# Adaptive-LayerNorm transformer block: multi-query attention and top-two mixture of experts

A Trainium2 kernel in raw Bass, and a series of changes to it. Each change is traced through the code, then its result is given.

The kernel runs as a sequence of blocks: conditioning and LayerNorm statistics, projections, attention, router, token sorting, experts and final mix, with batches or tiles alternating between two buffers. In attention, units of four heads are numbered `i * GP + m`; tensor computes trial scores two units ahead in banks 4 and 5, vector reduces them to `neg_max`, and tensor transposes that so that gpsimd can split it and sync can write it into `Q` as a shift. Scores go to banks 0 to 3, scalar exponentiates them into `P`, and tensor accumulates values in banks 6 and 7, from which vector normalizes. Each engine has its own program, and explicit semaphores, most of them counted from `START`, order the buffers and banks between engines. The expert block gathers rows by indirect DMA, runs two matmuls with a Gelu between them, and scatters the results.

## The inputs

The reference program's inputs, by name, type and shape:

~~~text
L0_attn_x: float32 [8, 512, 128]
L0_attn_Wq: float32 [128, 128]
L0_attn_Wk: float32 [8, 128]
L0_attn_Wv: float32 [8, 128]
L0_ffn_router_w: float32 [8, 128]
L0_ffn_w1: float32 [8, 512, 128]
L0_ffn_b1: float32 [8, 512]
L0_ffn_w2: float32 [8, 128, 512]
L0_ffn_b2: float32 [8, 128]
L0_c: float32 [8, 128]
L0_wmod: float32 [128, 768]
~~~

## The kernel

This version passes the check below. Parts that the changes do not touch are left out, as marked.

~~~python
import concourse.bass as bass
from concourse import mybir
from contextlib import ExitStack
FP32 = mybir.dt.float32
BF16 = mybir.dt.bfloat16
I32 = mybir.dt.int32
ALU = mybir.AluOpType
ACT = mybir.ActivationFunctionType
AX = mybir.AxisListType
B, S, D = 8, 512, 128
NH, DK = 16, 8
T = S // 128
NT = B * T
E, F = 8, 512
FC = F // 128
TS = 256
NST = (2 * B * S + E * (TS - 1)) // TS
ROWS = NST * TS // 128
G = 4
NG = NH // G
SCALE = DK ** -0.5
EPS = 1e-5
QUAD = 32
CONSTS = 4 * 128 + E + NT + 3
START = 64
SEMAPHORES = """
# ... lines 27 to 34 left out
FROM_ZERO = "gathered0 gathered1 scattered0 scattered1 out_stored0 out_stored1"
# ... lines 36 to 44 left out
def split_in_three(own, whole, rest, part):
# ... lines 46 to 48 left out
    own.link(own.eng.tensor_tensor(part[2], rest, part[1], ALU.subtract))
def pipeline(eng, count, stages):
    most = max(ahead for _, ahead in stages)
    for t in range(-most, 0):
        for stage, ahead in stages:
            if 0 <= t + ahead < count:
                stage(t + ahead, (t + ahead) % 2)
    turns = (count - most) // 2
    with eng.Fori(0, turns) as i:
        for p in (0, 1):
            for stage, ahead in stages:
                stage(i * 2 + (p + ahead), (p + ahead) % 2)
    for t in range(2 * turns, count):
        for stage, ahead in stages:
            if t + ahead < count:
                stage(t + ahead, (t + ahead) % 2)
def adaln_block(nc, x, wq_t, wk_t, wv_t, router_t, w1_t, b1_t, w2_t, b2, c_t, wmod, constants, shift_rows, out):
    q_parts = nc.dram_tensor("q_parts", (B, 3, D, S), BF16, kind="Internal").ap()
    k_parts = nc.dram_tensor("k_parts", (B, 3 * DK, S), BF16, kind="Internal").ap()
    v_cols = nc.dram_tensor("v_cols", (B, 128, T * QUAD), FP32, kind="Internal").ap()
    h_rows = nc.dram_tensor("h_rows", (B * S, D), FP32, kind="Internal").ap()
    y_rows = nc.dram_tensor("y_rows", (2 * B * S + NST * TS, D), FP32, kind="Internal").ap()
    out_rows = out.rearrange("b s d -> (b s) d")
    ctx = ExitStack()
    with ctx:
        def sb(name, shape, dt=FP32):
            return ctx.enter_context(nc.sbuf_tensor(name, shape, dt))
        semaphores = {name: ctx.enter_context(nc.semaphore(name)) for name in (SEMAPHORES + FROM_ZERO).split()}
        sem = semaphores.get
        X = sb("X", [128, NT, D])
# ... lines 79 to 100 left out
        GA, SB, CB, GB = range(4)
        eps = sb("eps", [128, 1])
        zero = sb("zero", [128, 1])
        ps = ctx.enter_context(nc.psum_tensor("ps", [128, 8 * 512], FP32))
        def bank(n, count=1):
            return ps[:, 512 * n:512 * (n + count)]
        Q = [sb(f"Q{p}", [128, NH, S], BF16) for p in (0, 1)]
        KM = [sb(f"KM{p}", [128, S], BF16) for p in (0, 1)]
        KS = [sb(f"KS{p}", [128, S], BF16) for p in (0, 1)]
        ln_stats = sb("ln_stats", [128, NT, 6])
        XC = 4
        LOADED = 5 * 16
# ... lines 113 to 118 left out
        ROW_ORDER = list(range(1, B)) + [0]
        def one(tensor, n):
            return tensor[:, bass.ds(n, 1), :].rearrange("p a d -> p (a d)")
        def row_stats(eng, stats, b):
            for t in range(T):
                eng.bn_stats(one(stats, b * T + t), one(X, b * T + t)).then_inc(stat_own, 1)
        def variances(own, stats, mean, var, tmp):
            even, odd = stats[:, :, 1], stats[:, :, 4]
            own.link(own.eng.tensor_tensor(tmp[:], even, odd, ALU.subtract))
            own.link(own.eng.tensor_tensor(mean[:], even, odd, ALU.add))
            own.link(own.eng.tensor_scalar(mean[:], mean[:], 0.5, None, ALU.mult))
            own.link(own.eng.tensor_tensor(tmp[:], tmp[:], tmp[:], ALU.mult))
            own.link(own.eng.tensor_tensor(var[:], stats[:, :, 2], stats[:, :, 5], ALU.add))
            own.link(own.eng.tensor_scalar(var[:], var[:], 1.0 / D, None, ALU.mult))
            own.link(own.eng.scalar_tensor_tensor(var[:], tmp[:], 0.25, var[:], ALU.mult, ALU.add))
# ... lines 134 to 138 left out
            def _(eng):
                eng.dma_start(cT[:], c_t).then_inc(c_loaded, 16)
                eng.dma_start(wm[:], wmod).then_inc(c_loaded, 16)
                eng.dma_start(consts[:], constants).then_inc(loaded, 16)
                eng.dma_start(wq[:], wq_t).then_inc(loaded, 16)
                eng.dma_start(wk[:], wk_t).then_inc(loaded, 16)
                eng.dma_start(wv[:], wv_t).then_inc(loaded, 16)
                eng.dma_start(rw[:], router_t).then_inc(loaded, 16)
            @block.scalar
            def _(eng):
                rows = x.rearrange("b (t p) d -> p (b t) d", p=128)
                for c, arrived in enumerate(x_arrived):
                    these = slice(c * NT // XC, (c + 1) * NT // XC)
                    eng.dma_start(X[:, these, :], rows[:, these, :]).then_inc(arrived, 16)
            @block.vector
            def _(eng):
                start(eng, 0, 3)
            @block.gpsimd
            def _(eng):
                start(eng, 1, 3)
            @block.tensor
            def _(eng):
                start(eng, 2, 3)
        ln_mean, ln_rstd, ln_tmp = (sb(n, [128, NT]) for n in ("ln_mean", "ln_rstd", "ln_tmp"))
        with nc.Block() as block:
            @block.sync
            def _(eng):
                eng.wait_ge(op_set, START + 2)
                for p in (0, 1):
                    for blk in range(3):
                        eng.dma_start(KS[p][QUAD * blk + 24:QUAD * blk + 32, :], shift_rows).then_inc(ones_loaded, 16)
                eng.wait_ge(x_arrived[-1], START + 16)
                eng.dma_start(W1[:, :, 0:F], w1_t).then_inc(experts_loaded, 16)
                eng.dma_start(W1[:, :, F:], b1_t).then_inc(experts_loaded, 16)
                eng.dma_start(W2[:], w2_t).then_inc(experts_loaded, 16)
                eng.dma_start(b2_row[:].rearrange("p e d -> p (e d)"), b2.rearrange("e d -> (e d)").partition_broadcast(128)).then_inc(experts_loaded, 16)
            @block.gpsimd
            def _(eng):
                for operand in (KS[0], KS[1], KM[0], KM[1], Q[0], Q[1]):
                    eng.memset(operand[:].bitcast(I32), 0).then_inc(op_set, 1)
            @block.scalar
            def _(eng):
                eng.wait_ge(c_loaded, START + 32)
                eng.wait_ge(const_set, START + 2)
                nc.scalar.activation(silu_den[:], cT[:], ACT.Exp, bias=zero[:], scale=-1.0).then_inc(silu_exp, 1)
                for n, b in enumerate(ROW_ORDER):
                    eng.wait_ge(row_done, START + n + 1)
                    nc.scalar.copy(mod_row[:, b, :, :].rearrange("p k d -> p (k d)"), bank(b)).then_inc(row_out, 1)
                eng.wait_ge(var_done, START + 7)
                nc.scalar.activation(ln_rstd[:], ln_rstd[:], ACT.Sqrt, bias=eps[:]).then_inc(std_done, 1)
            @block.vector
            def _(eng):
# ... lines 191 to 198 left out
                eng.wait_ge(loaded, START + LOADED)
                eng.tensor_copy(ident_b[:], ident).then_inc(dve_own, 1)
                eng.tensor_copy(line_b[:], line).then_inc(dve_own, 1)
                eng.wait_ge(col_done, START + 1)
                eng.tensor_copy(mod_col[:, 1, :], bank(0)[:, 0:B]).then_inc(col_out, 1)
                eng.tensor_scalar(mod_col[:, 0, :], bank(0)[:, B:2 * B], 1.0, None, ALU.add).then_inc(col_out, 1)
                for c, arrived in enumerate(x_arrived):
                    eng.wait_ge(arrived, START + 16)
                    for n in range(c * NT // XC, (c + 1) * NT // XC):
                        eng.bn_stats(ln_stats[:, n, :], X[:, n, :]).then_inc(stat_own, 1)
                eng.wait_ge(stat_own, START + NT)
                variances(Chain(eng, var_done), ln_stats, ln_mean, ln_rstd, ln_tmp)
# ... lines 211 to 213 left out
            def _(eng):
                eng.wait_ge(c_loaded, START + 32)
                eng.wait_ge(silu_done, START + 1)
                eng.matmul(bank(0)[:, 0:B], wm[:, 0:D], siluT[:], start=True, stop=True)
                eng.matmul(bank(0)[:, B:2 * B], wm[:, D:2 * D], siluT[:], start=True, stop=True).then_inc(col_done, 1)
                for b in ROW_ORDER:
                    if b == 0:
                        eng.wait_ge(col_out, START + 2)
                    eng.matmul(bank(b), silu_wide[:, b, :], wm[:, 2 * D:6 * D], start=True, stop=True).then_inc(row_done, 1)
        with ExitStack() as c1:
            def sb1(name, shape, dt=FP32):
                return c1.enter_context(nc.sbuf_tensor(name, shape, dt))
# ... lines 226 to 233 left out
            def projected(p, n):
                return bank(4 * p + 1 + n)[0:(D, DK)[n], :]
            with nc.Block() as block:
# ... lines 237 to 244 left out
                    def normalize(b, p):
                        eng.wait_ge(xT_done, START + b - 1)
                        for t in range(T):
                            eng.tensor_scalar(xn[p][:, t, :], one(X, b * T + t), ln_mean[:, bass.ds(b * T + t, 1)],
                                              ln_rstd[:, bass.ds(b * T + t, 1)], ALU.subtract, ALU.mult).then_inc(xn_done, 1)
# ... lines 250 to 277 left out
                def _(eng):
                    def lo(b, p):
                        for n in (0, 1):
                            eng.wait_ge(mid_done, START + b * 2 + n + 1)
                            eng.tensor_tensor(parts[p][0:(D, DK)[n], n, 2, :], rest[p][0:(D, DK)[n], n, :],
                                              parts[p][0:(D, DK)[n], n, 1, :], ALU.subtract).then_inc(lo_done, 1)
                    pipeline(eng, B, [(lo, 0)])
                @block.tensor
                def _(eng):
# ... lines 287 to 292 left out
                    def project(b, p):
# ... lines 294 to 301 left out
                        ins.then_inc(proj_done, 1)
                    pipeline(eng, B, [(turn_rows, 1), (project, 0)])
                @block.sync
                def _(eng):
                    def store(b, p):
                        eng.wait_ge(v_copied, START + b + 1)
                        eng.dma_start(v_cols[bass.ds(b, 1), :, :].rearrange("a p c -> (a p) c"),
                                      vcol[p][:].rearrange("p t c -> p (t c)")).then_inc(stored[p], 16)
                        eng.wait_ge(lo_done, START + (b + 1) * 2)
                        eng.dma_start(q_parts[bass.ds(b, 1), :, :, :].rearrange("a i p t -> p (a i) t"),
                                      parts[p][:, 0, :, :]).then_inc(stored[p], 16)
                        eng.dma_start(k_parts[bass.ds(b, 1), :, :].rearrange("a (i p) t -> p (a i) t", p=DK),
                                      parts[p][0:DK, 1, :, :]).then_inc(stored[p], 16)
                    pipeline(eng, B, [(store, 0)])
                    eng.wait_ge(ones_loaded, START + 6 * 16)
                    for p in (0, 1):
                        eng.wait_ge(stored[p], START + B // 2 * 48)
        with ExitStack() as c2:
            def sb2(name, shape, dt=FP32):
                return c2.enter_context(nc.sbuf_tensor(name, shape, dt))
            V = [sb2(f"V{p}", [128, T, QUAD]) for p in (0, 1)]
            P = [sb2(f"P{p}", [128, G, S]) for p in (0, 1)]
            neg_max = [sb2(f"neg_max{p}", [128, G * T]) for p in (0, 1)]
            neg_max_T = [sb2(f"neg_max_T{p}", [G * T, 128]) for p in (0, 1)]
            max_rest = [sb2(f"max_rest{p}", [G * T, 128]) for p in (0, 1)]
            max_parts = [sb2(f"max_parts{p}", [G * T, 3, 128], BF16) for p in (0, 1)]
# ... lines 328 to 331 left out
            RING = G * T
            X1_OPS = T + 1
            GP = 2 * NG
            LOADS = 9 + 3 + 3 + 1
            max_ring, ring_used, max_T, max_T_out, score_done, exp_done, pv_done, att_out, att_T, att_norm, recip_done = (
                sem(n) for n in ("max_ring", "ring_used", "max_T", "max_T_out", "score_done", "exp_done", "pv_done", "att_out",
                                 "att_T", "att_norm", "recip_done"))
            max_split, x1_own, guard_own = sem("max_split"), sem("x1_own"), sem("guard_own")
            batch_loaded = [sem(f"batch_loaded{p}") for p in (0, 1)]
            shift_loaded = [sem(f"shift_loaded{p}") for p in (0, 1)]
            with nc.Block() as block:
                @block.sync
                def _(eng):
# ... lines 345 to 357 left out
                    def shift(n_split, m):
                        p, h = (m // NG) % 2, (m % NG) * G
                        eng.wait_ge(max_split, START + n_split)
                        for blk in range(3):
                            at = QUAD * blk + 24
                            eng.dma_start(Q[p][at:at + 1, h:h + G, :], max_parts[m % 2][:, blk, :]).then_inc(shift_loaded[m % 2], 16)
                    def turn(i, last):
                        for m in range(GP):
                            if not (last and m == GP - 1):
                                shift((i * GP + m + 2) * 4, m + 1)
                            if m == NG and not last:
                                eng.wait_ge(pv_done, START + i * (GP * T) + NG * T)
                                load(i * 2 + 2, 0)
                            if m == GP - 1 and not last:
                                eng.wait_ge(pv_done, START + (i + 1) * (GP * T))
                                load(i * 2 + 3, 1)
                    load(0, 0)
                    load(1, 1)
                    shift(4, 0)
                    with eng.Fori(0, B // 2 - 1) as i:
                        turn(i, False)
                    turn(B // 2 - 1, True)
                @block.tensor
                def _(eng):
                    def maximum(unit, m, s, j):
                        eng.wait_ge(ring_used, START + unit - 1)
                        eng.matmul(bank(4 + j % 2), Q[(m // NG) % 2][:, (m % NG) * G + j, 128 * s:128 * (s + 1)],
                                   KM[(m // NG) % 2][:], start=True, stop=True).then_inc(max_ring, 1)
                    def turn_maxima(n, m):
                        eng.wait_ge(ring_used, START + (n + 1) * RING)
                        eng.wait_ge(att_norm, START + n - 1)
                        eng.transpose(bank(6 + m % 2)[0:G * T, 0:128], neg_max[m % 2][:], ident).then_inc(max_T, 1)
                    def scores(i, m, s, u):
                        p = (m // NG) % 2
                        if s == 0 and u == 0:
                            eng.wait_ge(shift_loaded[m % 2], START + (i * (GP // 2) + m // 2 + 1) * 48)
                        eng.wait_ge(exp_done, START + i * (GP * T * 2) + (m * T + s) * 2 + u - 1)
                        for j in range(2):
                            ins = eng.matmul(bank(2 * u + j), KS[p][:, 128 * s:128 * (s + 1)], Q[p][:, (m % NG) * G + 2 * u + j, :],
                                             start=True, stop=True)
                        ins.then_inc(score_done, 1)
                    def values(i, m, s, heads):
                        if heads[0] == 0:
                            eng.wait_ge(exp_done, START + i * (GP * T * 2) + (m * T + s) * 2 + 2)
                            if s == 0:
                                eng.wait_ge(max_T_out, START + i * GP + m + 1)
                        for j in heads:
                            ins = eng.matmul(bank(6 + m % 2)[QUAD * j:QUAD * (j + 1), :], V[(m // NG) % 2][:, s, :], P[s % 2][:, j, :],
                                             start=(s == 0), stop=(s == T - 1), tile_position=(0, QUAD * j))
                        if heads[-1] == G - 1:
                            ins.then_inc(pv_done, 1)
                    def back(i, m):
                        eng.wait_ge(att_out, START + i * GP + m + 1)
                        for t in range(T):
                            ins = eng.transpose(bank(6 + m % 2)[:, 128 * t:128 * (t + 1)], att_u[m % 2][:, 128 * t:128 * (t + 1)],
                                                ident)
                        ins.then_inc(att_T, 1)
                    def values_before(i, m, s, heads):
                        if s > 0:
                            values(i, m, s - 1, heads)
                        elif m > 0:
                            values(i, m - 1, T - 1, heads)
                    def turn(i, last):
                        for m in range(GP):
                            for s in range(T):
                                ahead = not (last and m >= GP - 2)
                                if ahead and m == NG - 2 and s == 0:
                                    eng.wait_ge(batch_loaded[1], START + (i + 1) * (16 * LOADS))
                                if ahead and m == GP - 2 and s == 0:
                                    eng.wait_ge(batch_loaded[0], START + (i + 2) * (16 * LOADS))
                                for j in range(G):
                                    if ahead:
                                        maximum((i * GP + m + 2) * RING + s * G + j, m + 2, s, j)
                                    if j % 2 == 0:
                                        scores(i, m, s, j // 2)
                                    else:
                                        values_before(i, m, s, (j - 1, j))
                                if s == 1 and m > 0:
                                    back(i, m - 1)
                                if s == 2 and not (last and m == GP - 1):
                                    turn_maxima(i * GP + m + 1, m + 1)
                        values(i, GP - 1, T - 1, range(G))
                        back(i, GP - 1)
                    eng.wait_ge(batch_loaded[0], START + 16 * LOADS)
                    for n in range(G * T):
                        maximum(n, 0, n // G, n % G)
                    turn_maxima(0, 0)
                    for n in range(G * T):
                        maximum(RING + n, 1, n // G, n % G)
                    with eng.Fori(0, B // 2 - 1) as i:
                        turn(i, False)
                    turn(B // 2 - 1, True)
                @block.scalar
                def _(eng):
                    def out_of_bank(i, m):
                        eng.wait_ge(pv_done, START + i * (GP * T) + (m + 1) * T)
                        nc.scalar.copy(att_u[m % 2][:], bank(6 + m % 2)).then_inc(att_out, 1)
                    def turn(i):
                        for m in range(GP):
                            for s in range(T):
                                eng.wait_ge(pv_done, START + i * (GP * T) + m * T + s - 1)
                                for u in range(2):
                                    eng.wait_ge(score_done, START + i * (GP * T * 2) + (m * T + s) * 2 + u + 1)
                                    nc.scalar.activation(P[s % 2][:, 2 * u:2 * u + 2, :],
                                                         bank(2 * u, 2).rearrange("p (j t) -> p j t", j=2),
                                                         ACT.Exp, bias=zero[:], scale=SCALE).then_inc(exp_done, 1)
                                if s == 0 and m > 0:
                                    out_of_bank(i, m - 1)
                        out_of_bank(i, GP - 1)
                    nc.scalar.preload_act_table(ACT.Exp)
                    with eng.Fori(0, B // 2) as i:
                        turn(i)
                @block.vector
                def _(eng):
                    def maxima(n, m, s, heads):
                        for j in heads:
                            eng.wait_ge(max_ring, START + n * RING + s * G + j + 1)
                            if s == 0 and j == 0:
                                eng.wait_ge(max_T, START + n - 1)
                            eng.tensor_reduce(neg_max[m % 2][:, j * T + s:j * T + s + 1], bank(4 + j % 2),
                                              AX.X, ALU.max, negate=True).then_inc(ring_used, 1)
                    def turn_maxima(n, m):
                        eng.wait_ge(max_T, START + n + 1)
                        eng.wait_ge(max_split, START + (n - 1) * 4)
                        eng.tensor_copy(neg_max_T[m % 2][:], bank(6 + m % 2)[0:G * T, 0:128]).then_inc(max_T_out, 1)
                    def normalize(i, m):
                        p, g = m // NG, m % NG
                        sums = bank(6 + m % 2).rearrange("p (t j c) -> p t j c", t=T, j=G)
                        eng.wait_ge(att_T, START + i * GP + m + 1)
                        eng.reciprocal(recip[m % 2][:], sums[:, :, :, DK]).then_inc(recip_done, 1)
                        eng.wait_ge(recip_done, START + i * GP + m + 1)
                        if g == 0:
                            eng.wait_ge(x1_own, START + (i * 2 + p - 1) * X1_OPS)
                        eng.tensor_tensor(att[p][:, :, g * G * DK:(g + 1) * G * DK].rearrange("p t (j d) -> p t j d", j=G),
                                          sums[:, :, :, 0:DK],
                                          recip[m % 2][:, :, :, None].to_broadcast([128, T, G, DK]), ALU.mult).then_inc(att_norm, 1)
                    def turn(i, last):
                        for m in range(GP):
                            for s in range(T):
                                ahead = not (last and m >= GP - 2)
                                if ahead:
                                    maxima(i * GP + m + 2, m + 2, s, (0, 1))
                                if s == 2 and m > 0:
                                    normalize(i, m - 1)
                                if s == 3 and not (last and m == GP - 1):
                                    turn_maxima(i * GP + m + 1, m + 1)
                                if ahead:
                                    maxima(i * GP + m + 2, m + 2, s, (2, 3))
                        normalize(i, GP - 1)
                    for s in range(T):
                        maxima(0, 0, s, range(G))
                    turn_maxima(0, 0)
                    for s in range(T):
                        maxima(1, 1, s, range(G))
                    with eng.Fori(0, B // 2 - 1) as i:
                        turn(i, False)
                    turn(B // 2 - 1, True)
                @block.gpsimd
                def _(eng):
                    def guard(g):
                        own = Chain(eng, guard_own, guarded[0])
                        own.link(eng.tensor_scalar(sign, g, 0.0, 2.0, ALU.is_ge, ALU.mult))
                        own.link(eng.tensor_scalar(sign, sign, -1.0, None, ALU.add))
# ... lines 521 to 524 left out
                    def split(n, m):
                        p = m % 2
                        own = Chain(eng, max_split, n * 4, passed)
                        eng.wait_ge(max_T_out, START + n + 1)
                        eng.wait_ge(shift_loaded[p], START + (n - p) * 24)
                        eng.sem_inc(passed, 1)
                        split_in_three(own, neg_max_T[p][:], max_rest[p][:], [max_parts[p][:, part, :] for part in range(3)])
                    def add(i, p):
                        b = i * 2 + p
                        own = Chain(eng, x1_own, b * X1_OPS)
                        eng.wait_ge(att_norm, START + i * GP + (p + 1) * NG)
                        for t in range(T):
                            ga = mod_row[:, bass.ds(b, 1), GA, :].rearrange("p a d -> p (a d)")
# ... lines 538 to 541 left out
                        eng.wait_ge(x1_own, START + (b + 1) * X1_OPS)
                    def turn(i, last):
                        for m in range(GP):
                            if not (last and m == GP - 1):
                                split(i * GP + m + 1, m + 1)
                            if m == NG:
                                add(i, 0)
                        add(i, 1)
                    guarded, sign = [0], gated[:, 0:4, :]
                    for kind in (GA, GB):
                        for half in range(0, B, 4):
                            guard(mod_row[:, half:half + 4, kind, :])
                    cb = mod_row[:, :, CB, :]
                    Chain(eng, guard_own, guarded[0]).link(eng.tensor_scalar(cb, cb, 1.0, None, ALU.add))
                    split(0, 0)
                    with eng.Fori(0, B // 2 - 1) as i:
                        turn(i, False)
                    turn(B // 2 - 1, True)
        logits = sb("logits", [128, NT, E])
        with ExitStack() as c3:
            def sb3(name, shape, dt=FP32):
                return c3.enter_context(nc.sbuf_tensor(name, shape, dt))
            stats = sb3("r_stats", [128, NT, 6])
            mean, rstd, tmp = (sb3(n, [128, NT]) for n in ("r_mean", "r_rstd", "r_tmp"))
            xn = [sb3(f"r_xn{p}", [128, T, D]) for p in (0, 1)]
            hn = [sb3(f"r_hn{p}", [128, T, D]) for p in (0, 1)]
            hT = [sb3(f"r_hT{p}", [D, S]) for p in (0, 1)]
            var2_done, rstd2_own, std2_done, xn2_done, xn_used, h2T_done, h2T_out, logit_done, logit_out = (
                sem(n) for n in ("var2_done", "rstd2_own", "std2_done", "xn2_done", "xn_used", "h2T_done", "h2T_out", "logit_done", "logit_out"))
            h_stored = [sem(f"h_stored{p}") for p in (0, 1)]
            with nc.Block() as block:
                @block.vector
                def _(eng):
                    with eng.Fori(0, B) as b:
                        row_stats(eng, stats, b)
                    eng.wait_ge(stat_own, START + 2 * NT)
                    variances(Chain(eng, var2_done), stats, mean, rstd, tmp)
                    eng.wait_ge(std2_done, START + 1)
                    eng.reciprocal(rstd[:], rstd[:]).then_inc(rstd2_own, 1)
                    eng.wait_ge(rstd2_own, START + 1)
                    def normalize(b, p):
                        eng.wait_ge(xn_used, START + b - 1)
                        for t in range(T):
                            eng.tensor_scalar(xn[p][:, t, :], one(X, b * T + t), mean[:, bass.ds(b * T + t, 1)],
                                              rstd[:, bass.ds(b * T + t, 1)], ALU.subtract, ALU.mult).then_inc(xn2_done, 1)
                        eng.wait_ge(xn2_done, START + b * (T + 1) + T)
                        cb = mod_row[:, bass.ds(b, 1), CB, :].to_broadcast([128, T, D])
                        eng.tensor_tensor(xn[p][:], xn[p][:], cb, ALU.mult).then_inc(xn2_done, 1)
                    def out_of_bank(b, p):
                        eng.wait_ge(logit_done, START + b + 1)
                        eng.tensor_copy(logits[:, bass.ds(b * T, T), :],
                                        bank(4 * p + 1)[:, 0:T * E].rearrange("p (t e) -> p t e", t=T)).then_inc(logit_out, 1)
                    pipeline(eng, B, [(normalize, 2), (out_of_bank, 0)])
                @block.gpsimd
                def _(eng):
                    def batch(b, p):
                        sbias = mod_row[:, bass.ds(b, 1), SB, :].to_broadcast([128, T, D])
                        eng.wait_ge(xn2_done, START + (b + 1) * (T + 1))
                        eng.wait_ge(h2T_done, START + b - 1)
                        eng.wait_ge(h_stored[p], START + (b - p) * 8)
                        eng.tensor_tensor(hn[p][:], xn[p][:], sbias, ALU.add).then_inc(xn_used, 1)
                    pipeline(eng, B, [(batch, 0)])
                @block.sync
                def _(eng):
                    def batch(b, p):
                        eng.wait_ge(xn_used, START + b + 1)
                        eng.dma_start(h_rows[bass.ds(b * S, S), :].rearrange("(t p) d -> p t d", p=128), hn[p][:]).then_inc(h_stored[p], 16)
                    pipeline(eng, B, [(batch, 0)])
                    for p in (0, 1):
                        eng.wait_ge(h_stored[p], START + B // 2 * 16)
                @block.scalar
                def _(eng):
                    def batch(b, p):
                        eng.wait_ge(h2T_done, START + b + 1)
                        eng.wait_ge(logit_done, START + b - 1)
                        nc.scalar.copy(hT[p][:], bank(4 * p)).then_inc(h2T_out, 1)
                    eng.wait_ge(var2_done, START + 7)
                    nc.scalar.activation(rstd[:], rstd[:], ACT.Sqrt, bias=eps[:]).then_inc(std2_done, 1)
                    pipeline(eng, B, [(batch, 0)])
                @block.tensor
                def _(eng):
                    def turn_rows(b, p):
                        eng.wait_ge(xn_used, START + b + 1)
                        eng.wait_ge(h2T_out, START + b - 1)
                        for t in range(T):
                            ins = eng.transpose(bank(4 * p)[:, 128 * t:128 * (t + 1)], hn[p][:, t, :], ident)
                        ins.then_inc(h2T_done, 1)
                    def route(b, p):
# ... lines 630 to 634 left out
                        ins.then_inc(logit_done, 1)
                    pipeline(eng, B, [(turn_rows, 1), (route, 0)])
        weight = sb("weight", [128, NT, 2])
        from_row = sb("from_row", [128, ROWS], I32)
        to_row = sb("to_row", [128, ROWS], I32)
        tile_expert = sb("tile_expert", [1, NST], I32)
        with ExitStack() as c4:
            def sb4(name, shape, dt=FP32):
                return c4.enter_context(nc.sbuf_tensor(name, shape, dt))
# ... lines 644 to 657 left out
            base = sb4("base", [128, E])
            beyond = sb4("beyond", [1, NST, E])
            expert_f = sb4("expert_f", [1, NST])
            place = sb4("place", [128, NT, 2])
            place_i = sb4("place_i", [128, NT, 2], I32)
# ... lines 663 to 674 left out
            with nc.Block() as block:
                @block.vector
                def _(eng):
# ... lines 678 to 716 left out
                    def marks(t, p):
                        eng.wait_ge(marks_used, START + (t - 1) * 2)
                        for n in range(2):
# ... lines 720 to 723 left out
                            eng.tensor_scalar(by_high[p][n][:, 1, :], line_b[:, 0:ROWS], hi, rest_of[:, n:n + 1],
                                              ALU.is_equal, ALU.mult).then_inc(marks_made, 1)
                    pipeline(eng, NT, [(marks, 0)])
                    eng.wait_ge(marks_used, START + NT * 2)
                    sums = bank(2)[:, 0:2 * ROWS].rearrange("p (a k) -> p a k", a=2)
# ... lines 729 to 736 left out
                    own.link(eng.tensor_scalar(from_row[:], from_row[:], 1, None, ALU.logical_shift_right))
                    own.link(eng.tensor_tensor(beyond[:], tile_number[0:1, :, None].to_broadcast([1, NST, E]),
                                               tiles_to[0:1, None, :].to_broadcast([1, NST, E]), ALU.is_ge))
                    own.link(eng.tensor_reduce(expert_f[:], beyond[:], AX.X, ALU.add))
                    own.link(eng.tensor_scalar(expert_f[:], expert_f[:], float(E - 1), None, ALU.min))
                    own.link(eng.tensor_copy(tile_expert[:], expert_f[:]))
                @block.scalar
                def _(eng):
                    eng.wait_ge(gap_done, START + 1)
                    nc.scalar.activation(share[:], gap[:], ACT.Exp, bias=zero[:]).then_inc(share_done, 1)
                @block.tensor
                def _(eng):
# ... lines 749 to 752 left out
                    def add_marks(t, p, first=False, final=False):
                        for n in range(2):
                            eng.wait_ge(marks_made, START + t * 6 + 3 * n + 3)
                            eng.matmul(bank(2)[:, 0:2 * ROWS], is_low[p][n][:], by_high[p][n][:].rearrange("p a k -> p (a k)"),
                                       start=first and n == 0, stop=final and n == 1).then_inc(marks_used, 1)
                    add_marks(0, 0, first=True)
                    add_marks(1, 1)
                    with eng.Fori(1, NT // 2 - 1) as i:
                        add_marks(i * 2, 0)
                        add_marks(i * 2 + 1, 1)
                    add_marks(NT - 2, 0)
                    add_marks(NT - 1, 1, final=True)
        with ExitStack() as c5:
            def sb5(name, shape, dt=FP32):
                return c5.enter_context(nc.sbuf_tensor(name, shape, dt))
            HALVES = TS // 128
# ... lines 769 to 783 left out
            with nc.Block() as block:
                @block.gpsimd
                def _(eng):
                    def gather(t, p):
                        eng.wait_ge(from_ready, START + t + 1)
                        eng.wait_ge(xsT_done, START + t - 1)
                        eng.sem_inc(passed, 1)
                        for a in range(HALVES):
                            eng.indirect_dma_start(xs[p][:, a, :], None, h_rows,
                                                   bass.IndirectOffsetOnAxis(ap=from_now[p][:, a:a + 1], axis=0)).then_inc(gathered[p], 16)
                    def scatter(t, p):
                        eng.wait_ge(y_out, START + (t + 1) * 2)
                        eng.sem_inc(passed, 1)
                        for a in range(HALVES):
                            eng.indirect_dma_start(y_rows, bass.IndirectOffsetOnAxis(ap=to_now[p][:, a:a + 1], axis=0),
                                                   ys[p][:, a, :], None).then_inc(scattered[p], 16)
                    pipeline(eng, NST, [(scatter, 0), (gather, 4)])
                    eng.wait_ge(scattered[0], (NST + 1) // 2 * (16 * HALVES))
                    eng.wait_ge(scattered[1], NST // 2 * (16 * HALVES))
                @block.vector
                def _(eng):
                    def where_from(t, p):
                        eng.wait_ge(xsT_done, START + t - 1)
                        eng.tensor_copy(from_now[p][:], from_row[:, bass.ds(t * HALVES, HALVES)]).then_inc(from_ready, 1)
                    def weights(t, p):
                        e = expert_of(eng, t)
                        eng.wait_ge(up_done, START + (t - 1) * 2)
                        eng.wait_ge(gelu_done, START + (t - 1) * FC)
                        eng.tensor_copy(w1_now[p][:], one(W1, e)).then_inc(w_copied, 1)
                    def transposed(t, p):
                        eng.wait_ge(xsT_done, START + t + 1)
                        eng.wait_ge(up_done, START + (t - 1) * 2)
                        eng.tensor_copy(xsT[p][:], bank(4 + p)[:, 0:TS]).then_inc(xsT_out, 1)
                    def results(t, p):
# ... lines 818 to 821 left out
                        eng.tensor_tensor(ys[p][:], bank(6 + p)[:, 0:HALVES * D].rearrange("q (a d) -> q a d", a=HALVES),
                                          b2_row[:, bass.ds(e, 1), :].to_broadcast([128, HALVES, D]), ALU.add).then_inc(y_out, 1)
                    pipeline(eng, NST, [(where_from, 4), (transposed, 2), (weights, 1), (results, 0)])
                @block.scalar
                def _(eng):
                    def gelu(t, p):
                        eng.wait_ge(down_done, START + t - 1)
                        for c in range(FC):
                            eng.wait_ge(up_done, START + t * 2 + c // 2 + 1)
                            nc.scalar.activation(hid[p][:, c, :], up_bank(p, c), ACT.Gelu,
                                                 bias=w1_now[p][:, F + c:F + c + 1]).then_inc(gelu_done, 1)
                    nc.scalar.preload_act_table(ACT.Gelu)
                    pipeline(eng, NST, [(gelu, 0)])
                @block.tensor
                def _(eng):
                    def turn_rows(t, p):
                        eng.wait_ge(gathered[p], (t - p + 2) * (8 * HALVES))
                        eng.wait_ge(xsT_out, START + t - 1)
                        for a in range(HALVES):
                            ins = eng.transpose(bank(4 + p)[:, 128 * a:128 * (a + 1)], xs[p][:, a, :], ident)
                        ins.then_inc(xsT_done, 1)
                    def up(t, p):
# ... lines 844 to 850 left out
                    def down(t, p):
# ... lines 852 to 859 left out
                        ins.then_inc(down_done, 1)
                    pipeline(eng, NST, [(turn_rows, 2), (up, 1), (down, 0)])
        with ExitStack() as c6:
            def sb6(name, shape, dt=FP32):
                return c6.enter_context(nc.sbuf_tensor(name, shape, dt))
# ... lines 865 to 870 left out
            MIX_OPS = T + 2
            with nc.Block() as block:
                @block.sync
                def _(eng):
                    def load(b, p):
                        eng.wait_ge(mix_own, START + (b - 1) * MIX_OPS)
                        eng.dma_start(y[p][:], y_rows[bass.ds(b * (2 * S), 2 * S), :].rearrange("(t p n) d -> p t n d", p=128, n=2)
                                      ).then_inc(y_loaded[p], 16)
                    pipeline(eng, B, [(load, 0)])
                @block.scalar
                def _(eng):
                    def batch(b, p):
                        eng.wait_ge(y_loaded[p], START + (b - p + 2) * 8)
                        eng.wait_ge(mix_own, START + (b - 1) * MIX_OPS)
                        for t in range(T):
                            nc.scalar.activation(first[p][:, t, :], y[p][:, t, 0, :], ACT.Copy,
                                                 scale=one(weight, b * T + t)[:, 0:1]).then_inc(first_done, 1)
                    pipeline(eng, B, [(batch, 0)])
                @block.vector
                def _(eng):
                    def mix(b, p):
                        eng.wait_ge(first_done, START + (b + 1) * T)
                        eng.wait_ge(out_stored[p], (b - p) * 8)
                        for t in range(T):
                            eng.scalar_tensor_tensor(res[p][:, t, :], y[p][:, t, 1, :], one(weight, b * T + t)[:, 1:2],
                                                     first[p][:, t, :], ALU.mult, ALU.add).then_inc(mix_own, 1)
                        eng.wait_ge(mix_own, START + b * MIX_OPS + T)
                        gb = mod_row[:, bass.ds(b, 1), GB, :].to_broadcast([128, T, D])
                        eng.tensor_tensor(res[p][:], res[p][:], gb, ALU.mult).then_inc(mix_own, 1)
                        eng.wait_ge(mix_own, START + b * MIX_OPS + T + 1)
                        eng.tensor_tensor(res[p][:], res[p][:], X[:, bass.ds(b * T, T), :], ALU.add).then_inc(mix_own, 1)
                    pipeline(eng, B, [(mix, 0)])
                @block.gpsimd
                def _(eng):
                    def store(b, p):
                        eng.wait_ge(mix_own, START + (b + 1) * MIX_OPS)
                        eng.dma_start(out_rows[bass.ds(b * S, S), :].rearrange("(t p) d -> p t d", p=128), res[p][:]).then_inc(out_stored[p], 16)
                    pipeline(eng, B, [(store, 0)])
                    for p in (0, 1):
                        eng.wait_ge(out_stored[p], B // 2 * 16)
def kernel(L0_attn_x, L0_attn_Wq, L0_attn_Wk, L0_attn_Wv, L0_ffn_router_w, L0_ffn_w1, L0_ffn_b1, L0_ffn_w2, L0_ffn_b2,
# ... lines 912 to 946 left out
    args = [nc.dram_tensor(name, a.shape, mybir.dt.from_np(a.dtype), kind="ExternalInput").ap() for name, a in arrays.items()]
    out = nc.dram_tensor("out", (B, S, D), FP32, kind="ExternalOutput").ap()
# ... lines 949 to 952 left out
~~~

## The check

Each version is built for the chip and then run in the instruction-level simulator with its race detector on. The run must end, and the outputs must be finite and agree with the reference within bounds. A version can fail by a data race (a PSUM bank conflict among them), a semaphore race, a deadlock, NaN or inf, wrong values, a read of memory that it has not written, or a refusal by the build. The simulator fills memory that was never written with NaN and refuses most reads of bytes that still belong to an earlier tile.

## Change 1, to the kernel above

~~~diff
--- before.py
+++ after.py
@@ -499,7 +499,7 @@
                                     maxima(i * GP + m + 2, m + 2, s, (0, 1))
                                 if s == 2 and m > 0:
                                     normalize(i, m - 1)
-                                if s == 3 and not (last and m == GP - 1):
+                                if s == 0 and not (last and m == GP - 1):
                                     turn_maxima(i * GP + m + 1, m + 1)
                                 if ahead:
                                     maxima(i * GP + m + 2, m + 2, s, (2, 3))
~~~

The vector engine's call of `turn_maxima` in the attention turn moves from step `s == 3` to step `s == 0`, between the two calls of `maxima`. Two things are to be checked: whether each `neg_max_T[m % 2]` is overwritten only after `max_split` shows its last reader done, and whether the `max_T` count awaited there can be reached without any `ring_used` or `att_norm` increment that vector issues later.

The chain of `split(n, m)` starts at `max_split` count `n * 4`, so split `n - 2`, the previous reader of `neg_max_T[m % 2]`, ends at `(n - 1) * 4`. The copy still follows `eng.wait_ge(max_split, START + (n - 1) * 4)`, so the overwrite is ordered.

The prologues leave `ring_used` at START+32 and `max_T` at START+1. At `m = 0`, `s = 0` vector runs `maxima(2, 2, 0, (0, 1))`, which brings `ring_used` to START+34, and then `turn_maxima(1, 1)` waits for `max_T` START+2.

That increment belongs to tensor's `turn_maxima(1, 1)`, called at `s == 2` behind `maximum` for units 32 to 43. Its `att_norm` wait is only START+0, but each `maximum` waits `ring_used` START+`unit - 1`. Units 34 and 35 need 33 and 34 and pass. Unit 36, at `s = 1`, `j = 0`, needs START+35. The 35th increment is the first reduce of `maxima(2, 2, 0, (2, 3))`, which vector issues after `turn_maxima`. Tensor waits for that reduce and vector waits for the transpose behind unit 36, so neither moves.

Verdict: it deadlocks.

Result: the version deadlocked.

~~~text
DeadlockException: Deadlock detected!
simulate(): machine quiescent with 8 timeline(s) still parked — deadlock:
  Core 0: PE waits for DVE, DVE waits for PE.
  The program has branches, so an instruction said to be still to come may never run.
  Core 0: PE is stuck at I-1217 (Matmult, kernel.py:384): ring_used (Sem111) is 98 and must be >= 99. DVE I-3435 (TensorReduce, kernel.py:477) adds 1 on each pass of its loop, and DVE is stuck in that loop at I-6995; 223 more instructions would add to it.
  Core 0: DVE is stuck at I-6995 (FusedRegOps, just before kernel.py:482): max_T (Sem112) is 65 and must be >= 66. PE I-1283 (Matmult, kernel.py:389) would add 1, but comes 37 instructions after I-1217, where PE is stuck; 14 more instructions would add to it.
[cut]
~~~

## Change 2, to the kernel above

~~~diff
--- before.py
+++ after.py
@@ -385,13 +385,15 @@
                                    KM[(m // NG) % 2][:], start=True, stop=True).then_inc(max_ring, 1)
                     def turn_maxima(n, m):
                         eng.wait_ge(ring_used, START + (n + 1) * RING)
-                        eng.wait_ge(att_norm, START + n - 1)
-                        eng.transpose(bank(6 + m % 2)[0:G * T, 0:128], neg_max[m % 2][:], ident).then_inc(max_T, 1)
-                    def scores(i, m, s, u):
+                        eng.wait_ge(exp_done, START + (n - 1) * (2 * T))
+                        eng.transpose(bank(3)[0:G * T, 0:128], neg_max[m % 2][:], ident).then_inc(max_T, 1)
+                    def scores(i, m, s, u, turned):
                         p = (m // NG) % 2
                         if s == 0 and u == 0:
                             eng.wait_ge(shift_loaded[m % 2], START + (i * (GP // 2) + m // 2 + 1) * 48)
                         eng.wait_ge(exp_done, START + i * (GP * T * 2) + (m * T + s) * 2 + u - 1)
+                        if s == 0 and u == 1 and turned:
+                            eng.wait_ge(max_T_out, START + i * GP + m + 2)
                         for j in range(2):
                             ins = eng.matmul(bank(2 * u + j), KS[p][:, 128 * s:128 * (s + 1)], Q[p][:, (m % NG) * G + 2 * u + j, :],
                                              start=True, stop=True)
@@ -400,7 +402,7 @@
                         if heads[0] == 0:
                             eng.wait_ge(exp_done, START + i * (GP * T * 2) + (m * T + s) * 2 + 2)
                             if s == 0:
-                                eng.wait_ge(max_T_out, START + i * GP + m + 1)
+                                eng.wait_ge(att_norm, START + i * GP + m - 1)
                         for j in heads:
                             ins = eng.matmul(bank(6 + m % 2)[QUAD * j:QUAD * (j + 1), :], V[(m // NG) % 2][:, s, :], P[s % 2][:, j, :],
                                              start=(s == 0), stop=(s == T - 1), tile_position=(0, QUAD * j))
@@ -429,13 +431,13 @@
                                     if ahead:
                                         maximum((i * GP + m + 2) * RING + s * G + j, m + 2, s, j)
                                     if j % 2 == 0:
-                                        scores(i, m, s, j // 2)
+                                        scores(i, m, s, j // 2, not (last and m == GP - 1))
                                     else:
                                         values_before(i, m, s, (j - 1, j))
+                                    if s == 0 and j == 1 and not (last and m == GP - 1):
+                                        turn_maxima(i * GP + m + 1, m + 1)
                                 if s == 1 and m > 0:
                                     back(i, m - 1)
-                                if s == 2 and not (last and m == GP - 1):
-                                    turn_maxima(i * GP + m + 1, m + 1)
                         values(i, GP - 1, T - 1, range(G))
                         back(i, GP - 1)
                     eng.wait_ge(batch_loaded[0], START + 16 * LOADS)
@@ -479,7 +481,7 @@
                     def turn_maxima(n, m):
                         eng.wait_ge(max_T, START + n + 1)
                         eng.wait_ge(max_split, START + (n - 1) * 4)
-                        eng.tensor_copy(neg_max_T[m % 2][:], bank(6 + m % 2)[0:G * T, 0:128]).then_inc(max_T_out, 1)
+                        eng.tensor_copy(neg_max_T[m % 2][:], bank(3)[0:G * T, 0:128]).then_inc(max_T_out, 1)
                     def normalize(i, m):
                         p, g = m // NG, m % NG
                         sums = bank(6 + m % 2).rearrange("p (t j c) -> p t j c", t=T, j=G)
~~~

The transpose of the maxima moves to `bank(3)` and, on the tensor engine, to step `s == 0`, with the waits of `turn_maxima`, `scores` and `values` changed to match. Two things are to be checked: whether the `max_T_out` count awaited in `scores` can be reached without matmuls that tensor issues after that wait, and whether `bank(3)` has been read by its last exponential before the transpose writes it.

At `m = 0`, `s = 0` tensor issues `maximum` for units 32 and 33, then `turn_maxima(1, 1)`, which lifts `max_T` to START+2, then `maximum` for unit 34. `scores` with `u = 1` follows and waits for `max_T_out` START+2, while the prologue's copy has given only START+1.

The second copy is vector's `turn_maxima(1, 1)`, still under `if s == 3`. In front of it stand all of vector's `maxima` for `s = 0` to 2 and half of those for `s = 3`. At `s = 0` heads 0, 1 and 2 find `max_ring` START+33, 34 and 35. Head 3 needs START+36, which `maximum` for unit 35 adds at `j = 3`, after the waiting `scores`. Tensor waits for vector's copy, and vector waits for tensor's next `maximum`; the circle is closed.

For `bank(3)`, each unit has `2 * T` = 8 exponentials. `eng.wait_ge(exp_done, START + (n - 1) * (2 * T))` covers every unit up to `n - 2`, including the last read of `bank(3)` before the transpose, so that place holds.

Verdict: it deadlocks.

Result: the version deadlocked.

~~~text
DeadlockException: Deadlock detected!
simulate(): machine quiescent with 11 timeline(s) still parked — deadlock:
  Core 0: PE waits for DVE, DVE waits for PE.
  The program has branches, so an instruction said to be still to come may never run.
  Core 0: PE is stuck at I-1218 (Matmult, kernel.py:398): max_T_out (Sem113) is 65 and must be >= 66. DVE I-3549 (TensorCopy, kernel.py:484) would add 1, but comes 23 instructions after I-3500, where DVE is stuck; 14 more instructions would add to it.
  Core 0: DVE is stuck at I-3500 (TensorReduce, kernel.py:479): max_ring (Sem110) is 99 and must be >= 100. PE I-1180 (Matmult, kernel.py:384) adds 1 on each pass of its loop, and PE is stuck in that loop at I-1218; 223 more instructions would add to it.
[cut]
~~~

## Change 3, to the kernel above

~~~diff
--- before.py
+++ after.py
@@ -385,13 +385,15 @@
                                    KM[(m // NG) % 2][:], start=True, stop=True).then_inc(max_ring, 1)
                     def turn_maxima(n, m):
                         eng.wait_ge(ring_used, START + (n + 1) * RING)
-                        eng.wait_ge(att_norm, START + n - 1)
-                        eng.transpose(bank(6 + m % 2)[0:G * T, 0:128], neg_max[m % 2][:], ident).then_inc(max_T, 1)
-                    def scores(i, m, s, u):
+                        eng.wait_ge(exp_done, START + (n - 1) * (2 * T))
+                        eng.transpose(bank(3)[0:G * T, 0:128], neg_max[m % 2][:], ident).then_inc(max_T, 1)
+                    def scores(i, m, s, u, turned):
                         p = (m // NG) % 2
                         if s == 0 and u == 0:
                             eng.wait_ge(shift_loaded[m % 2], START + (i * (GP // 2) + m // 2 + 1) * 48)
                         eng.wait_ge(exp_done, START + i * (GP * T * 2) + (m * T + s) * 2 + u - 1)
+                        if s == 0 and u == 1 and turned:
+                            eng.wait_ge(max_T_out, START + i * GP + m + 2)
                         for j in range(2):
                             ins = eng.matmul(bank(2 * u + j), KS[p][:, 128 * s:128 * (s + 1)], Q[p][:, (m % NG) * G + 2 * u + j, :],
                                              start=True, stop=True)
@@ -400,7 +402,7 @@
                         if heads[0] == 0:
                             eng.wait_ge(exp_done, START + i * (GP * T * 2) + (m * T + s) * 2 + 2)
                             if s == 0:
-                                eng.wait_ge(max_T_out, START + i * GP + m + 1)
+                                eng.wait_ge(att_norm, START + i * GP + m - 1)
                         for j in heads:
                             ins = eng.matmul(bank(6 + m % 2)[QUAD * j:QUAD * (j + 1), :], V[(m // NG) % 2][:, s, :], P[s % 2][:, j, :],
                                              start=(s == 0), stop=(s == T - 1), tile_position=(0, QUAD * j))
@@ -429,13 +431,13 @@
                                     if ahead:
                                         maximum((i * GP + m + 2) * RING + s * G + j, m + 2, s, j)
                                     if j % 2 == 0:
-                                        scores(i, m, s, j // 2)
+                                        scores(i, m, s, j // 2, not (last and m == GP - 1))
                                     else:
                                         values_before(i, m, s, (j - 1, j))
+                                    if s == 0 and j == 1 and not (last and m == GP - 1):
+                                        turn_maxima(i * GP + m + 1, m + 1)
                                 if s == 1 and m > 0:
                                     back(i, m - 1)
-                                if s == 2 and not (last and m == GP - 1):
-                                    turn_maxima(i * GP + m + 1, m + 1)
                         values(i, GP - 1, T - 1, range(G))
                         back(i, GP - 1)
                     eng.wait_ge(batch_loaded[0], START + 16 * LOADS)
@@ -479,7 +481,7 @@
                     def turn_maxima(n, m):
                         eng.wait_ge(max_T, START + n + 1)
                         eng.wait_ge(max_split, START + (n - 1) * 4)
-                        eng.tensor_copy(neg_max_T[m % 2][:], bank(6 + m % 2)[0:G * T, 0:128]).then_inc(max_T_out, 1)
+                        eng.tensor_copy(neg_max_T[m % 2][:], bank(3)[0:G * T, 0:128]).then_inc(max_T_out, 1)
                     def normalize(i, m):
                         p, g = m // NG, m % NG
                         sums = bank(6 + m % 2).rearrange("p (t j c) -> p t j c", t=T, j=G)
@@ -499,7 +501,7 @@
                                     maxima(i * GP + m + 2, m + 2, s, (0, 1))
                                 if s == 2 and m > 0:
                                     normalize(i, m - 1)
-                                if s == 3 and not (last and m == GP - 1):
+                                if s == 0 and not (last and m == GP - 1):
                                     turn_maxima(i * GP + m + 1, m + 1)
                                 if ahead:
                                     maxima(i * GP + m + 2, m + 2, s, (2, 3))
~~~

The transpose of the maxima moves to `bank(3)`, its waits change, and both the tensor and vector engines now call `turn_maxima` at step `s == 0`. Two things are to be checked: whether `exp_done` and `max_T_out` keep scores and transposed maxima apart in `bank(3)`, and whether tensor and vector each reach the increments of `max_T`, `max_T_out` and `ring_used` that the other awaits.

`bank(3)` is used by scores only at `u = 1`. In unit M, transpose M+1 waits for `exp_done` START+8M; eight exponentials per unit make that every read through unit M-1. The next write of `bank(3)` is unit M's `scores` at `s = 0`, `u = 1`, which waits for `max_T_out` START+M+2, the count after copy M+1. Exponential, transpose, copy and scores are therefore in sequence. Banks 6 and 7 no longer carry the transpose, and `values` at `s = 0` waits for `att_norm` START+M-1, which is `normalize` of unit M-2, the bank's previous user; vector issues that before step M.

Tensor issues `maximum` for `j = 0, 1` of unit M+2, then the transpose. The transpose needs `ring_used` START+16(M+2), all reduces through unit M+1, which vector issues before step M. Vector then needs only those two `max_ring` increments, `max_T` START+M+2, and `max_split` START+4M from split M-1 to post `max_T_out`. After that tensor passes `scores`. `maximum` for `j = 2, 3` needs at most the two reduces placed before vector's copy, so neither engine awaits an increment behind its partner's wait.

Verdict: it passes the check.

Result: the version passed the check.

## Change 4, on top of change 3

~~~diff
--- before.py
+++ after.py
@@ -481,7 +481,7 @@
                     def turn_maxima(n, m):
                         eng.wait_ge(max_T, START + n + 1)
                         eng.wait_ge(max_split, START + (n - 1) * 4)
-                        eng.tensor_copy(neg_max_T[m % 2][:], bank(3)[0:G * T, 0:128]).then_inc(max_T_out, 1)
+                        eng.tensor_copy(neg_max_T[m % 2][:], bank(6 + m % 2)[0:G * T, 0:128]).then_inc(max_T_out, 1)
                     def normalize(i, m):
                         p, g = m // NG, m % NG
                         sums = bank(6 + m % 2).rearrange("p (t j c) -> p t j c", t=T, j=G)
~~~

The vector engine's `turn_maxima` now copies `neg_max_T` from `bank(6 + m % 2)` instead of `bank(3)`, and the tensor engine's code stays as it was. Two things are to be checked: whether the bank that the copy reads holds the transposed `neg_max` that `max_T` announces, and whether that read is ordered against the writes of `values` and `back` to the same bank.

Tensor's `turn_maxima` transposes `neg_max` into `bank(3)[0:G * T, 0:128]` and raises `max_T` for it. The copy now reads `bank(6 + m % 2)[0:G * T, 0:128]`. For `n = 2`, at step `m = 1`, that is bank 6, where `values` has just completed heads 0 and 1 of unit 0. Row 8 there is head 0's denominator, the row that `normalize` later reads as `sums[:, :, :, DK]`. The copy therefore holds attention sums in place of the negated maxima.

The read itself is ordered. Matmuls complete in program order, so `max_T` covers heads 0 and 1; heads 2 and 3 follow the `max_T_out` wait in `scores`, and `back` follows `att_out`, which needs their `pv_done`.

Row 8 is `j * T + s` for head 2, queries 0 to 127, so `shift` adds a positive denominator to those scores. It sums 512 exponentials, and unit 0 took its own shift from leftovers in bank 6, so none is bounded by 1. A mean of 0.5 gives 256; times `SCALE`, 0.354, that is about 90, beyond the 88.7 where fp32 exp overflows. `ACT.Exp` writes inf into `P`.

Verdict: it produces NaN or inf.

Result: the version produced NaN or inf.

~~~text
NonfiniteError: dt.float32@ps_set:[[4096, 128], [1, 1024]]_acted has 7871 nonfinite elements, 6.005096435546875%
~~~

## Change 5, to the kernel above

~~~diff
--- before.py
+++ after.py
@@ -561,7 +561,6 @@
         with ExitStack() as c3:
             def sb3(name, shape, dt=FP32):
                 return c3.enter_context(nc.sbuf_tensor(name, shape, dt))
-            stats = sb3("r_stats", [128, NT, 6])
             mean, rstd, tmp = (sb3(n, [128, NT]) for n in ("r_mean", "r_rstd", "r_tmp"))
             xn = [sb3(f"r_xn{p}", [128, T, D]) for p in (0, 1)]
             hn = [sb3(f"r_hn{p}", [128, T, D]) for p in (0, 1)]
@@ -572,10 +571,9 @@
             with nc.Block() as block:
                 @block.vector
                 def _(eng):
-                    with eng.Fori(0, B) as b:
-                        row_stats(eng, stats, b)
+                    row_stats(eng, ln_stats, B - 1)
                     eng.wait_ge(stat_own, START + 2 * NT)
-                    variances(Chain(eng, var2_done), stats, mean, rstd, tmp)
+                    variances(Chain(eng, var2_done), ln_stats, mean, rstd, tmp)
                     eng.wait_ge(std2_done, START + 1)
                     eng.reciprocal(rstd[:], rstd[:]).then_inc(rstd2_own, 1)
                     eng.wait_ge(rstd2_own, START + 1)
@@ -797,7 +795,7 @@
                         for a in range(HALVES):
                             eng.indirect_dma_start(y_rows, bass.IndirectOffsetOnAxis(ap=to_now[p][:, a:a + 1], axis=0),
                                                    ys[p][:, a, :], None).then_inc(scattered[p], 16)
-                    pipeline(eng, NST, [(scatter, 0), (gather, 4)])
+                    pipeline(eng, NST, [(gather, 4), (scatter, 0)])
                     eng.wait_ge(scattered[0], (NST + 1) // 2 * (16 * HALVES))
                     eng.wait_ge(scattered[1], NST // 2 * (16 * HALVES))
                 @block.vector
~~~

The router phase drops `r_stats`, calls `row_stats` into `ln_stats` for batch `B - 1` alone, and the expert phase's gpsimd pipeline lists `gather` before `scatter`. Two things are to be checked: whether `gather` can obtain its `from_ready` and `xsT_done` counts without the `scatter` now behind it, and whether `stat_own` reaches `START + 2 * NT` with `ln_stats` describing the updated `X` of every batch.

In gpsimd's turn t, `gather` for tile t+4 waits for `from_ready` START+t+5 and `xsT_done` START+t+3. The first comes from `where_from`, which leads vector's turn t, and the second from `turn_rows` for tile t+2, which leads tensor's turn t. `scatter` for tile t waits for `y_out` START+2(t+1), thus for `results` of tile t, which vector issues after that `where_from`. Scatters through t-1 still precede the gather, so the new order holds.

`row_stats` adds one to `stat_own` for each of T = 4 tiles. The first LayerNorm adds NT = 32, which brings it to 96. Eight trips of the removed loop added another 32, exactly the awaited START+64 = 128. The single call for `B - 1` adds 4, which leaves 100.

Vector therefore stops at `eng.wait_ge(stat_own, START + 2 * NT)` in front of `variances`. `var2_done` never rises for scalar's Sqrt, vector never normalizes, and gpsimd, tensor and sync wait behind it. A second fault, that 28 of the 32 entries of `ln_stats` describe the old `X`, lies behind this wait and is never used.

Verdict: it deadlocks.

Result: the version deadlocked.

~~~text
DeadlockException: Deadlock detected!
simulate(): machine quiescent with 13 timeline(s) still parked — deadlock:
  The program has branches, so an instruction said to be still to come may never run.
  Core 0: DVE is stuck at I-4883 (TensorTensor, kernel.py:127): stat_own (Sem166) is 100 and must be >= 128. Everything found on this core that adds to it has run; DVE I-4881 (BNStats, kernel.py:124) is the last in program order.
  Core 0: PE is stuck at I-5227 (EventSemaphore, just before kernel.py:625): xn_used (Sem125) is 64 and must be >= 65. PL I-5131 (TensorTensor, kernel.py:600) would add 1, but comes 3 instructions after I-5124, where PL is stuck; 1 more instruction would add to it.
  Core 0: SP
~~~
